# A change to a kernel

A Trainium2 kernel in Tile. Each change is traced through the code before it is run; then its result is given, and at the end why.

## The inputs

The reference program's inputs, by name, type and shape:

~~~text
x: float32 [64, 256, 256]
adj: float32 [64, 256, 256]
L0_gnn_W_ioux: float32 [512, 256]
L0_gnn_b_ioux: float32 [512]
L0_gnn_W_iouh: float32 [512, 256]
L0_gnn_b_iouh: float32 [512]
L0_gnn_W_coux: float32 [256, 256]
L0_gnn_b_coux: float32 [256]
L0_gnn_W_couh: float32 [256, 256]
L0_gnn_b_couh: float32 [256]
L1_gnn_W: float32 [256, 256]
L1_gnn_b: float32 [256]
L2_gnn_Wv: float32 [256, 256]
L2_gnn_bv: float32 [256]
L2_gnn_Wk: float32 [256, 256]
L2_gnn_bk: float32 [256]
L2_gnn_Wq: float32 [256, 256]
L2_gnn_bq: float32 [256]
L2_gnn_Wo: float32 [256, 256]
L2_gnn_bo: float32 [256]
L3_gnn_Wq: float32 [256, 256]
L3_gnn_bq: float32 [256]
L3_gnn_Wk: float32 [256, 256]
L3_gnn_bk: float32 [256]
L3_gnn_Wv: float32 [256, 256]
L3_gnn_bv: float32 [256]
L3_gnn_Wo: float32 [256, 256]
L3_gnn_bo: float32 [256]
~~~

## The kernel

This version passes the check below. Parts that the changes do not touch are left out, as marked.

~~~python
import math
from contextlib import ExitStack
import concourse.bass as bass
import concourse.tile as tile
from concourse import mybir
from concourse.masks import make_identity
from concourse._compat import with_exitstack
F32 = mybir.dt.float32
BF16 = mybir.dt.bfloat16
AF = mybir.ActivationFunctionType
ALU = mybir.AluOpType
AX = mybir.AxisListType
NEG = 9000000000000000.0
EPS = 1e-5
FMAX = 3.0e38
P = 128
def _load_w(nc, pool, w, name):
    t = pool.tile([P, 2, w.shape[1]], F32, name=name)
    nc.scalar.dma_start(t, w.rearrange("(k p) n -> p k n", p=P))
    return t
def _load_row(nc, pool, b, name):
    n = b.shape[0]
    t = pool.tile([P, n], F32, name=name)
    nc.scalar.dma_start(t, b.unsqueeze(0).to_broadcast([P, n]))
    return t
def _load_col(nc, t, b):
    with nc.allow_non_contiguous_dma(reason="bias vector across partitions"):
        nc.scalar.dma_start(t, b.rearrange("(c p) -> p c", p=P))
def _load_wT(nc, tmp, psum, w, ident, dst, name):
    n = w.shape[0] // P
    nat = tmp.tile([P, n, 256], F32, name=f"nat_{name}")
    nc.sync.dma_start(nat, w.rearrange("(c p) d -> p c d", p=P))
    for c in range(n):
        pt = psum.tile([P, 2, P], F32, tag="wt", name=f"wt_{name}_{c}")
        for k in range(2):
            nc.tensor.transpose(pt[:, k, :], nat[:, c, k * P:(k + 1) * P], ident)
        nc.vector.tensor_copy(dst(c), pt)
def _split_bf16(nc, pool, dst, src, name):
    shape = list(src.shape)
    rest = pool.tile(shape, F32, name=f"{name}_rest")
    nc.vector.tensor_copy(rest, src)
    for s in range(3):
        part = pool.tile(shape, BF16, name=f"{name}_{s}")
        nc.vector.tensor_copy(part, rest)
        if s < 2:
            back = pool.tile(shape, F32, name=f"{name}_back{s}")
            nc.vector.tensor_copy(back, part)
            nc.vector.tensor_sub(rest, rest, back)
        nc.sync.dma_start(dst[s:s + 1], part)
def _recurrence(tc, ident, Hd, x, adj, W_ioux, b_ioux, W_iouh, b_iouh, W_coux, b_coux, W_couh, b_couh):
    nc = tc.nc
    B, N, D = x.shape
    T = 32
    NB = N // T
    U = 8
    LAG = U + 1
    W = 2 * T
    GB = 8
    XB = 4
    NG = B // 4
    HB = B // 2
    FAR = (2, 4, 4, 4, 4, 4, 3, 4)
    with ExitStack() as ctx:
        const = ctx.enter_context(tc.tile_pool(name="r_const", bufs=1))
        WxT = const.tile([P, 2, 2, 3, P], F32, name="WxT")
        WhT = const.tile([P, 2, 2, 3, P], F32, name="WhT")
        bias3 = const.tile([3, 2, 3, P], BF16, name="bias3")
        ones3 = const.tile([3, B], BF16, name="ones3")
        tri = const.tile([P, P], F32, name="tri")
        window = [const.tile([P, T], F32, name=f"window{w}") for w in range(2)]
        dinv = const.tile([P, N], F32, name="dinv")
        Hw = const.tile([P, HB, D], F32, name="Hw")
        def ring(lo, hi):
            while lo < hi:
                end = min(hi, (lo // W + 1) * W)
                yield lo, end, lo % W
                lo = end
        with tc.tile_pool(name="r_setup", bufs=1) as tmp, tc.tile_pool(
            name="r_setup_ps", bufs=2, space=bass.MemoryType.PSUM
        ) as tps:
            for WT, wi, wc, s in ((WxT, W_ioux, W_coux, "x"), (WhT, W_iouh, W_couh, "h")):
                _load_wT(nc, tmp, tps, wi, ident, lambda c: WT[:, :, c % 2, c // 2 * 2, :], "i" + s)
                _load_wT(nc, tmp, tps, wc, ident, lambda c: WT[:, :, c, 1, :], "c" + s)
            bx, bh = (tmp.tile([1, 2, 3, P], F32, name=f"bias_{s}") for s in "xh")
            for t, bi, bc in ((bx, b_ioux, b_coux), (bh, b_iouh, b_couh)):
                for g in range(2):
                    nc.scalar.dma_start(
                        t[:, :, 2 * g, :],
                        bi[g * D:(g + 1) * D].rearrange("(c d) -> c d", c=2).unsqueeze(0),
                    )
                nc.scalar.dma_start(t[:, :, 1, :], bc.rearrange("(c d) -> c d", c=2).unsqueeze(0))
            nc.vector.tensor_add(bx, bx, bh)
            _split_bf16(nc, tmp, bias3, bx, "bias")
            span = tmp.tile([W, T // U, U], F32, name="span")
            nc.gpsimd.memset(span, 1.0)
# ... lines 96 to 99 left out
            for w in range(2):
                first = (w * T - W + T // 2) % W
                for lo, hi, at in ring(first, first + W):
                    for g in range(2):
                        nc.sync.dma_start(
                            window[w][g * W + at:g * W + at + hi - lo],
                            span[lo - first:hi - first].rearrange("p a u -> p (a u)"),
                        )
        nc.vector.memset(ones3, 1.0)
        nc.gpsimd.memset(Hw, 0.0)
        nc.gpsimd.memset(tri, 1.0)
# ... lines 111 to 114 left out
        dram = ctx.enter_context(tc.tile_pool(name="r_dram", bufs=2, space=bass.MemoryType.DRAM))
        Us = dram.tile([2, B, N, P], F32, name="Us", bufs=1)
        def x_product(pb, at, A, Xs):
            for jc, (a, xs) in enumerate(zip(A, Xs)):
                nc.tensor.matmul(
                    pb[:, at, :], a, xs, start=(jc == 0), stop=(jc == len(A) - 1)
                )
        def x_out(half, b, ub):
            for c in range(2):
                nc.sync.dma_start(
                    Us[c, b:b + 4, half * P:(half + 1) * P, :].rearrange("b i f -> i b f"),
                    ub[:, :, c * P:(c + 1) * P],
                )
        with tc.tile_pool(name="r_first", bufs=2) as tmp, tc.tile_pool(
            name="r_first_ps", bufs=4, space=bass.MemoryType.PSUM
        ) as tps:
            for g in range(0, B, GB):
                A = tmp.tile([P, 2, GB, P], F32, tag="A", name=f"xA_{g}")
                Xs = tmp.tile([P, 2, GB, D], F32, tag="X", name=f"xX_{g}")
                for jc in range(2):
                    rows = slice(jc * P, (jc + 1) * P)
                    nc.sync.dma_start(A[:, jc], adj[g:g + GB, rows, 0:P].rearrange("b j i -> j b i"))
                    nc.scalar.dma_start(Xs[:, jc], x[g:g + GB, rows, :].rearrange("b j d -> j b d"))
                nc.gpsimd.tensor_mul(
                    A[:, 0], A[:, 0], tri.unsqueeze(1).to_broadcast([P, GB, P])
                )
                for n in range(0, GB, 4):
                    ub = tmp.tile([P, 4, D], F32, tag="ub", name=f"xu_{g}_{n}")
                    for e in range(0, 4, 2):
                        pb = tps.tile([P, 2, D], F32, tag="x", name=f"xp_{g}_{n}_{e}")
                        for q in range(2):
# ... lines 146 to 149 left out
                            )
                        (nc.vector.tensor_copy if e else nc.scalar.copy)(ub[:, e:e + 2, :], pb)
                    x_out(0, g + n, ub)
        blk = ctx.enter_context(tc.tile_pool(name="r_blk", bufs=2))
        stream = ctx.enter_context(tc.tile_pool(name="r_stream", bufs=2))
        work = ctx.enter_context(tc.tile_pool(name="r_work", bufs=2))
        ps = ctx.enter_context(tc.tile_pool(name="r_ps", bufs=1, space=bass.MemoryType.PSUM))
        copies = []
        loads = []
        transfers = {}
        def next_of(queue, n):
            if queue:
                queue.pop(0)(n)
        def copy_later(out, in_, then=None):
            def f(n):
                nc.scalar.copy(out, in_)
                if then:
                    then(n)
            copies.append(f)
        def load_later(out, in_):
            begun = []
            def f(n):
                nc.scalar.dma_start(out, in_)
                begun.append(n)
            loads.append(f)
            return begun
        def at_step(n, f):
            transfers.setdefault(n, []).append(f)
        def base_bank(shape, name):
            return ps.tile(shape, F32, tag="base", name=name, bufs=3)
        def degrees(k):
            R = 4
            HT = T // 2
            deg = work.tile([P, HT], F32, tag="deg", name=f"deg_{k}")
            for r in range(0, HT, R):
                rows = stream.tile([P, R, N], F32, tag="rows", name=f"rows_{k}_{r}", bufs=1)
                for h in range(2):
                    at = k * T + h * HT + r
                    nc.sync.dma_start(rows[h * B:(h + 1) * B], adj[:, at:at + R, :])
                yield
                for e in range(0, R, 2):
# ... lines 191 to 194 left out
            zero = work.tile([P, HT], F32, tag="deg0", name=f"deg0_{k}")
# ... lines 196 to 201 left out
            for h in range(2):
                at = k * T + h * HT
                for c in range(2):
                    nc.sync.dma_start(dinv[c * B:(c + 1) * B, at:at + HT], deg[h * B:(h + 1) * B])
        def sums_in(a):
            sums[a] = ACC = blk.tile([P, U, P], F32, tag="ACC", name=f"ACC_{a}", bufs=4)
            nc.sync.dma_start(
                ACC, Us[:, :, a * U:(a + 1) * U, :].rearrange("c b i f -> (c b) i f")
            )
        def x_side():
            def load(g):
                A = stream.tile([P, XB, P], F32, tag="xA", name=f"xA2_{g}")
                Xs = stream.tile([P, XB, D], F32, tag="xX", name=f"xX2_{g}")
                last = None
                for to, of in ((A, adj[g:g + XB, P:N, P:N]), (Xs, x[g:g + XB, P:N, :])):
                    last = load_later(to, of.rearrange("b j d -> j b d"))
                return A, Xs, last
            def cut(tile, lo, n):
                A, _, last = tile
                while not last:
                    next_of(loads, n)
                nc.gpsimd.tensor_mul(
                    A[:, lo:lo + 2], A[:, lo:lo + 2], tri.unsqueeze(1).to_broadcast([P, 2, P])
                )
# ... lines 226 to 228 left out
            for g in range(0, B, XB):
                A, Xs, last = tiles.pop(0)
                ub = stream.tile([P, 4, D], F32, tag="ub", name=f"xu2_{g}")
# ... lines 232 to 258 left out
        def early_load(got=[]):
            _, k, lo, hi, t = early.pop(0)
            rows = hi - lo
            if t == 0:
                Es[k, lo] = dram.tile([2, NG, 4, T, P], F32, name=f"Es_{k}_{lo}", bufs=1)
            Hs = stream.tile([P, GB, D], F32, tag="Hs", name=f"Hs_{k}_{lo}_{t}", bufs=4)
# ... lines 265 to 267 left out
            if t % 2 == 0:
                A = stream.tile([P, 2 * GB, T], F32, tag="A", name=f"A_{k}_{lo}_{t}")
# ... lines 270 to 273 left out
                got[:] = [A]
            early_in.append((last, k, lo, hi, t, Hs, *got))
        def early_ahead(n):
            if len(early_in) < 4 and early and early[0][0] <= n:
                if early[0][1] * T < P or not x_left:
                    early_load()
        def early_fill(n):
            if early_pb:
                pb, e = early_pb.pop(), 1
            else:
                if not early_in or not all(f and n > f[0] + 1 for f in early_in[0][0]):
                    return False
                _, k, lo, _, t = early_in[0][0:5]
                pb, e = base_bank([P, 2, D], f"early_{k}_{lo}_{t}"), 0
                early_pb.append(pb)
            _, k, lo, hi, t, Hs, A = early_in[0]
            for q in range(4):
                nc.tensor.matmul(
                    pb[q * T:(q + 1) * T, e, :], A[0:hi - lo, t % 2 * GB + e * 4 + q, :],
                    Hs[0:hi - lo, e * 4 + q, :], start=True, stop=True,
                )
            if e:
                early_in.pop(0)
                if t % 2 == 0:
                    early_ub[:] = [stream.tile([P, 4, D], F32, tag="ub", name=f"eu_{k}_{lo}_{t}")]
                ub = early_ub[0]
                def store():
                    for c in range(2):
                        nc.sync.dma_start(
                            Es[k, lo][c, 2 * t - 2:2 * t + 2].rearrange("n q i f -> (q i) n f"),
                            ub[:, :, c * P:(c + 1) * P],
                        )
                copy_later(
                    ub[:, t % 2 * 2:t % 2 * 2 + 2, :], pb,
                    (lambda n: at_step(n + 1, store)) if t % 2 else None,
                )
            return True
        def early_in_part(first):
            k, i = divmod(first, T)
            for (kk, lo), E in Es.items():
                if kk == k:
                    part = blk.tile([P, U, P], F32, tag="early", name=f"early_sb_{first}_{lo}")
                    nc.sync.dma_start(
                        part, E[:, :, :, i:i + U, :].rearrange("c n q i f -> (c n q) i f")
                    )
                    early_parts.append((first, part))
        early_parts = []
        def late_load(k, n=None):
            An = blk.tile([P, HB, U, T // U], F32, tag="An", name=f"An_{k}")
            raw = stream.tile([P, HB, T], F32, tag="raw", name=f"raw_{k}", bufs=1)
            first, last = k * T - W + T // 2, k * T + T // 2
            if first < 0:
                nc.gpsimd.memset(raw, 0.0)
            begun = []
            for lo, hi, at in ring(max(first, 0), last):
                for g in range(2):
                    to = raw[g * W + at:g * W + at + hi - lo]
                    of = adj[g * HB:(g + 1) * HB, lo:hi, k * T:(k + 1) * T].rearrange(
                        "b j i -> j b i"
                    )
                    if n is None:
                        nc.scalar.dma_start(to, of)
                    else:
                        begun.append(load_later(to, of))
            def cut(lo):
                assert all(begun)
                part = raw[:, lo:lo + HB // 4].rearrange("p b (s u) -> p b s u", u=U)
                take = window[k % 2].rearrange("p (s u) -> p s u", u=U).unsqueeze(1)
                nc.gpsimd.tensor_mul(
                    An[:, lo:lo + HB // 4].rearrange("p b u s -> p b s u"), part,
                    take.to_broadcast(list(part.shape)),
                )
            for e in range(4):
                if n is None:
                    cut(e * HB // 4)
                else:
                    at_step(n + 13 + e, lambda e=e: cut(e * HB // 4))
            return An
        def late(first):
            k, i = divmod(first, T)
            An = tables[k]["An"]
            lb = stream.tile([P, NG, D], F32, tag="lb", name=f"lb_{first}", bufs=1)
            Lb = dram.tile([2, NG, 4, U, P], F32, tag="Lb", name=f"Lb_{first}")
            sides[first] = blk.tile([P, U, P], F32, tag="late", name=f"late_sb_{first}", bufs=1)
            def send():
                for c in range(2):
                    nc.sync.dma_start(
                        Lb[c].rearrange("n q u f -> (q u) n f"),
                        lb[i // U::T // U, :, c * P:(c + 1) * P],
                    )
            def receive():
                nc.sync.dma_start(sides[first], Lb.rearrange("c n q u f -> (c n q) u f"))
            def then(n):
                at_step(n, send)
                at_step(n + 1, receive)
            n = yield
            for u in range(0, NG // 2, 2):
                pb = [base_bank([P, 2, D], f"late_{first}_{u}_{g}") for g in range(2)]
                for e in range(2):
                    for q in range(4):
                        for g in range(2):
                            rows = slice(g * W, (g + 1) * W)
                            b = (u + e) * 4 + q
                            nc.tensor.matmul(
                                pb[g][q * T:(q + 1) * T, e, :],
                                An[rows, b].rearrange("p u s -> p (u s)"),
                                Hw[rows, b, :], start=True, stop=True,
                            )
                    if e:
                        for g in range(2):
                            at = g * NG // 2 + u
                            copy_later(
                                lb[:, at:at + 2, :], pb[g],
                                then if g and u + 2 == NG // 2 else None,
                            )
                    n = yield
        def load_S(k):
            S = blk.tile([P, LAG + T, T], F32, tag="S", name=f"S_{k}")
            lag = min(LAG, k * T)
            nc.scalar.dma_start(
                S[0:B, LAG - lag:], adj[:, k * T - lag:(k + 1) * T, k * T:(k + 1) * T]
            )
            if not lag:
                nc.gpsimd.memset(S[:, LAG - 1], 0.0)
            def double():
                nc.sync.dma_start(S[B:, LAG - lag:], S[0:B, LAG - lag:])
            return S, double
        def chain_S(k):
            Sd = blk.tile([P, T], F32, tag="Sd", name=f"Sd_{k}")
            flat = tables[k]["S"].rearrange("p j i -> p (j i)")
            first = (LAG - 1) * T
            nc.vector.tensor_mul(
                Sd, flat[:, first:first + (T - 1) * (T + 1) + 1:T + 1],
                dinv[:, k * T:(k + 1) * T],
            )
            return Sd
        def load_x(a):
            xq = stream.tile([P, U // 2, D], F32, tag="xq", name=f"xq_{a}", bufs=1)
            for h in range(2):
                at = a * U + h * U // 2
                nc.sync.dma_start(xq[h * B:(h + 1) * B], x[:, at:at + U // 2, :])
            return xq
        def flip_x(a, e, xq):
            pt = base_bank([P, 2, 2, P], f"xqT_ps_{a}_{e}")
            for i in range(2):
                for c in range(2):
                    nc.tensor.transpose(
                        pt[:, i, c, :], xq[:, 2 * e + i, c * P:(c + 1) * P], ident
                    )
            t = xqT[a, e] = stream.tile(
                [P, 2, 2, P], F32, tag="xqT", name=f"xqT_{a}_{e}", bufs=4
            )
            copy_later(t, pt)
        def bias_part(G, gates):
            for o in range(2):
                nc.tensor.matmul(
                    G[o * B:(o + 1) * B], ones3, bias3[:, o, gates], start=True, stop=False,
                    skip_group_check=True,
                )
        def x_part(G, n, kc, gates):
            a, u = divmod(n, U)
            h, i = divmod(u, U // 2)
            for o in range(2):
                nc.tensor.matmul(
                    G[o * B:(o + 1) * B], xqT[a, i // 2][:, i % 2, kc, h * B:(h + 1) * B],
                    WxT[:, kc, o, gates], start=False, stop=False, skip_group_check=True,
                )
        def h_part(G, g, hT):
            for kc in range(2):
                for o in range(2):
                    nc.tensor.matmul(
                        G[o * B:(o + 1) * B], hT[:, kc * B:(kc + 1) * B], WhT[:, kc, o, g],
                        start=False, stop=(kc == 1), skip_group_check=True,
                    )
        def flip(src, tag, n):
            pt = ps.tile([P, P], F32, tag="flip", name=f"{tag}_ps_{n}")
            nc.tensor.transpose(pt, src, ident)
            t = new(tag, n)
            nc.scalar.copy(t, pt)
            return t
        def new(tag, n, bufs=2):
            return work.tile([P, P], F32, tag=tag, name=f"{tag}_{n}", bufs=bufs)
        def cell(j, m, count=1):
            a, u = divmod(m, U)
            k, i = divmod(m, T)
            return sums[a][:, u:u + count, :], tables[k]["S"][:, LAG + j - k * T, i:i + count]
        def push(count):
            for _ in range(min(count, len(pushes))):
                m, j = pushes.pop(0)
                acc, s = cell(j, m)
                nc.vector.scalar_tensor_tensor(
                    acc[:, 0, :], keep[:, j % 2, :], s, acc[:, 0, :], ALU.mult, ALU.add
                )
        def flush(lo, hi):
            for lo, hi, at in ring(max(lo, 0), hi):
                for g in range(2):
                    nc.sync.dma_start(
                        Hd[lo:hi, g * HB:(g + 1) * HB, :],
                        Hw[g * W + at:g * W + at + hi - lo],
                    )
        def state(n):
            h = keep[:, n % 2, :]
            nc.vector.tensor_add(h, zcc, keep[:, 2, :])
            hs = new("hs", n, 7)
            nc.scalar.copy(hs, h)
            ring_in.append((n, hs))
            return hs
        def into_ring():
            n, hs = ring_in.pop(0)
            for o in range(2):
                nc.sync.dma_start(Hw[n % W::W, :, o * P:(o + 1) * P], hs[o * B:(o + 1) * B])
        def push_far(j, hs, first, count):
            acc, s = cell(j, first, count)
            tmp = work.tile([P, 4, P], F32, tag="far", name=f"far_{j}_{first}", bufs=1)
            shape = [P, count, P]
            nc.gpsimd.tensor_mul(
                tmp[:, 0:count, :], hs.unsqueeze(1).to_broadcast(shape),
                s.unsqueeze(2).to_broadcast(shape),
            )
            nc.gpsimd.tensor_add(acc, acc, tmp[:, 0:count, :])
        tables = {k: {} for k in range(NB)}
        sums = {}
        sides = {}
        xqT = {}
        pushes = []
        ring_in = []
        for _ in degrees(0):
# ... lines 501 to 503 left out
        tables[0]["Sd"] = chain_S(0)
        tables[0]["An"] = late_load(0)
        for a in range(3):
            sums_in(a)
        xq = {0: load_x(0)}
        for e in range(2):
            flip_x(0, e, xq[0])
            next_of(copies, 0)
        xq[1] = load_x(1)
        rc = ps.tile([P, 2, P], F32, tag="rc", name="rc_0", bufs=2)
        z = ps.tile([P, P], F32, tag="z", name="z_ps_0")
        for G, gates in ((rc, slice(0, 2)), (z, 2)):
            bias_part(G, gates)
            for kc in range(2):
                x_part(G, 0, kc, gates)
        keep = ps.tile([P, 4, P], F32, tag="keep", name="keep")
        xp = new("xp", 0)
        nc.vector.tensor_scalar(xp, sums[0][:, 0, :], dinv[:, 0:1], None, ALU.mult)
        zcc = hs = None
        late_side = background = None
        behind = []
        x_left = x_side()
        next(x_left)
        def fill(side, n):
            try:
                side.send(n)
                return True
            except StopIteration:
                return False
        def fill_early(n):
            nonlocal x_left
            if not early_fill(n):
                for _ in range(2 if p in (6, 7) else 1):
                    if x_left and not fill(x_left, n):
                        x_left = None
        ctx.enter_context(tc.manual_schedule())
        for n in range(N):
            k, i = divmod(n, T)
            p = n % U
            last = n + 1 == N
            xpT = flip(xp, "xpT", n)
            far = []
            if n:
                assert all(j == n - 2 for _, j in pushes)
                hs = state(n - 1)
                end = min((n - 1) // U * U + 2 * U, N)
                to = list(range(n + 1, end))
                near = to[:len(to) - min(FAR[p], len(to) - 1)] if to else []
                far = to[len(near):]
                pushes += [(m, n - 1) for m in near]
                pushes.sort()
                if p == 0:
                    behind = [(n - 1, hs, m, 4) for m in range(end, min(end + U, N), 4)]
                if p > 3:
                    for _ in range(min(2, len(ring_in))):
                        into_ring()
            if p == 0 and U < n + U < N:
                late_side = late(n + U)
                next(late_side)
            r, c = rc[:, 0, :], rc[:, 1, :]
            if p == 0:
                if n + U < N:
                    flip_x(n // U + 1, 0, xq[n // U + 1])
            elif p < 4:
                fill(late_side, n) if late_side else None
            else:
                fill_early(n)
            h_part(r, 0, xpT)
            while pushes and pushes[0][0] == n + 1:
                push(1)
            if not last:
                kk, ii = divmod(n + 1, T)
                ready = new("ready", n)
                nc.gpsimd.tensor_mul(
                    ready, sums[(n + 1) // U][:, (n + 1) % U, :],
                    dinv[:, n + 1:n + 2].to_broadcast([P, P]),
                )
            push(3)
            if far:
                push_far(n - 1, hs, far[0], len(far))
            if behind:
                push_far(*behind.pop(0))
            if p in (3, 4):
                half = slice((p - 3) * U // 2, (p - 2) * U // 2)
                for first, part in early_parts:
                    acc = sums[first // U][:, half]
                    nc.gpsimd.tensor_add(acc, acc, part[:, half])
                if p == 4:
                    early_parts.clear()
            h_part(z, 2, xpT)
            if p < 4:
                for _ in range(2 if p == 0 else 1):
                    fill(late_side, n) if late_side else None
            else:
                fill_early(n)
            nc.scalar.activation(r, r, AF.Sigmoid)
            rx = new("rx", n)
            nc.vector.tensor_mul(rx, r, xp)
            zc = new("zc", n)
            nc.scalar.activation(zc, z, AF.Sigmoid, scale=-1.0)
            nc.scalar.activation(z, z, AF.Sigmoid)
            rT = flip(rx, "rT", n)
            push(1)
            zx = keep[:, 2, :]
            nc.vector.tensor_mul(zx, z, xp)
            if not last:
                rc = ps.tile([P, 2, P], F32, tag="rc", name=f"rc_{n + 1}", bufs=2)
                bias_part(rc, slice(0, 2))
                x_part(rc, n + 1, 0, slice(0, 2))
            h_part(c, 1, rT)
            for _ in range(2 if p == 3 else 1):
                next_of(copies, n)
            if not last:
                Sd = tables[kk]["Sd"][:, ii:ii + 1]
                v = keep[:, 3, :]
                nc.vector.scalar_tensor_tensor(v, zx, Sd, ready, ALU.mult, ALU.add)
                push(4)
                x_part(rc, n + 1, 1, slice(0, 2))
                z = ps.tile([P, P], F32, tag="z", name=f"z_ps_{n + 1}")
                bias_part(z, 2)
                for kc in range(2):
                    x_part(z, n + 1, kc, 2)
            if p == 4 and n + 4 < N:
                flip_x(n // U + 1, 1, xq.pop(n // U + 1))
            nc.scalar.activation(c, c, AF.Tanh)
            zcc = new("zcc", n)
            nc.vector.tensor_mul(zcc, zc, c)
            if not last:
                xp = new("xp", n + 1)
                nc.vector.scalar_tensor_tensor(xp, zcc, Sd, v, ALU.mult, ALU.add)
            next_of(copies, n)
            if p < 4:
                for _ in range(2):
                    next_of(loads, n)
            if p in (5, 6) and n + 8 - p in sides:
                half = slice(0, U // 2) if p == 6 else slice(U // 2, U)
                part = sums[n // U + 1][:, half]
                nc.gpsimd.tensor_add(part, part, sides[n + 8 - p][:, half])
            for f in transfers.pop(n, ()):
                f()
# ... lines 644 to 647 left out
            if p == 5 and n // U + 2 < N // U:
                xq[n // U + 2] = load_x(n // U + 2)
            if i == 20:
                flush(n - 4 - T, n - 4)
# ... lines 652 to 668 left out
def _layers(tc, ident, Hd, x, adj, w1, b1, l2, l3, out):
    nc = tc.nc
    B, N, D = x.shape
    HEADS = 8
    HD = D // HEADS
    G = P // HD
    ISQ = 1.0 / math.sqrt(HD)
    with ExitStack() as ctx:
        const = ctx.enter_context(tc.tile_pool(name="l_const", bufs=1))
        W1T = const.tile([P, 2, D], F32, name="W1T")
        W2 = {n: _load_w(nc, const, l2["W" + n], f"W2{n}") for n in "qkvo"}
        W3 = {n: _load_w(nc, const, l3["W" + n], f"W3{n}") for n in "qkvo"}
        b1_r = _load_row(nc, const, b1, "b1_r")
        b2_r = {n: _load_row(nc, const, l2["b" + n], f"b2{n}_r") for n in "vo"}
        b3_r = _load_row(nc, const, l3["bo"], "b3o_r")
        cols = const.tile([P, 5, 2], F32, name="b_cols")
        for s, b in enumerate((l2["bq"], l2["bk"], l3["bq"], l3["bk"], l3["bv"])):
            _load_col(nc, cols[:, s, :], b)
        mhalf = const.tile([P, 2], F32, name="mhalf")
        nc.gpsimd.memset(mhalf, -0.5)
        with tc.tile_pool(name="l_setup", bufs=1) as tmp, tc.tile_pool(
            name="l_setup_ps", bufs=2, space=bass.MemoryType.PSUM
        ) as tps:
            _load_wT(nc, tmp, tps, w1, ident, lambda c: W1T[:, :, c * P:(c + 1) * P], "w1")
            bv = tmp.tile([P, 2, P], F32, name="bv3")
            nc.vector.tensor_copy(bv, cols[:, 4, :].unsqueeze(2).to_broadcast([P, 2, P]))
            pb = tps.tile([P, D], F32, tag="wt", name="bv3_ps")
            for k in range(2):
                nc.tensor.matmul(pb, bv[:, k, :], W3["o"][:, k, :], start=(k == 0), stop=(k == 1))
            nc.vector.tensor_add(b3_r, b3_r, pb)
        io = ctx.enter_context(tc.tile_pool(name="l_io", bufs=3))
        work = ctx.enter_context(tc.tile_pool(name="l_work", bufs=2))
        small = ctx.enter_context(tc.tile_pool(name="l_small", bufs=8))
        ps = ctx.enter_context(tc.tile_pool(name="l_ps", bufs=2, space=bass.MemoryType.PSUM))
        def norm(y, t):
            mv = small.tile([P, 2, 2], F32, tag="mv", name=f"mv_{t}")
            for c in range(2):
                st = small.tile([P, 6], F32, tag="st", name=f"st_{t}_{c}")
                nc.vector.bn_stats(st, y[:, c, :])
                nc.vector.bn_aggr(mv[:, c, :], st)
            rstd = small.tile([P, 2], F32, tag="rstd", name=f"rstd_{t}")
# ... lines 710 to 716 left out
        def flipped(src, t):
            pt = ps.tile([P, 2, D], F32, tag="tr", name=f"tr_{t}")
            for a in range(2):
                for c in range(2):
                    nc.tensor.transpose(
                        pt[:, a, c * P:(c + 1) * P], src[:, c, a * P:(a + 1) * P], ident
                    )
            return pt
        def flip(src, tag, t, copy, bufs=2):
            dst = work.tile([P, 2, D], F32, tag=tag, name=f"{tag}_{t}", bufs=bufs)
            copy(dst, flipped(src, t))
            return dst
        def product(lhsT, rhs, t):
            pm = ps.tile([P, 2, D], F32, tag="mm", name=f"mm_{t}")
            for c in range(2):
                for k in range(2):
                    nc.tensor.matmul(
                        pm[:, c, :], lhsT[:, k, c * P:(c + 1) * P], rhs[:, k, :],
                        start=(k == 0), stop=(k == 1),
                    )
            return pm
        def rows(b):
            return b.unsqueeze(1).to_broadcast([P, 2, D])
        def softmax_rows(dst, src, neg, c, scale, mx, sums):
            nc.vector.tensor_tensor_reduce(
                out=dst[:, c, :], in0=src[:, c, :], in1=neg[:, c, :], scale=-scale, scalar=FMAX,
                op0=ALU.add, op1=ALU.min, accum_out=mx,
            )
            nc.scalar.activation(
                dst[:, c, :], dst[:, c, :], AF.Exp, bias=mx, scale=-1.0, accum_out=sums
            )
        def layer_1(b, g):
            y = io.tile([P, 2, D], F32, tag="y", name=f"y_{b}", bufs=4)
            nc.sync.dma_start(y, Hd[:, b, :].rearrange("(c p) d -> p c d", p=P))
            xin = io.tile([P, 2, D], F32, tag="xin", name=f"xin_{b}")
            nc.sync.dma_start(xin, x[b].rearrange("(c p) d -> p c d", p=P))
            ad = io.tile([P, 2, N], F32, tag="ad", name=f"ad_{b}", bufs=4)
            nc.sync.dma_start(ad, adj[b].rearrange("(c p) m -> p c m", p=P))
            g["y"], g["ad"] = y, ad
            nc.gpsimd.tensor_add(y, y, xin)
            norm(y, f"0_{b}")
            deg = small.tile([P, 2], F32, tag="deg", name=f"deg_l_{b}")
            nc.vector.tensor_reduce(deg, ad, AX.X, ALU.add)
            some = small.tile([P, 2], F32, tag="some", name=f"some_{b}")
            nc.vector.tensor_scalar(some, deg, 0.0, None, ALU.is_equal)
            dis = small.tile([P, 2], F32, tag="dis", name=f"dis_{b}")
# ... lines 763 to 768 left out
            adT = work.tile([P, 2, N], F32, tag="adT", name=f"adT_{b}")
            for c in range(2):
                nc.scalar.activation(adT[:, c, :], adT_ps[:, c, :], AF.Copy, scale=dis[:, c:c + 1])
            yield
            xT = flip(y, "xT", f"1_{b}", nc.scalar.copy, 3)
            yield
            t_ps = product(xT, W1T, f"t_{b}")
            t = work.tile([P, 2, D], F32, tag="t", name=f"t_{b}")
# ... lines 777 to 779 left out
            r = work.tile([P, 2, D], F32, tag="g", name=f"g_{b}")
# ... lines 781 to 785 left out
        def layer_2(b, g):
            y, ad = g["y"], g["ad"]
            neg = work.tile([P, 2, N], F32, tag="neg2", name=f"neg2_{b}")
            nc.gpsimd.tensor_scalar(neg, ad, -1.0, NEG, ALU.add, ALU.mult)
            neg3 = work.tile([P, 2, N], F32, tag="neg3", name=f"neg3_{b}")
# ... lines 791 to 795 left out
            for s, n in enumerate("qk"):
                pm = product(W2[n], xT, f"2{n}_{b}")
                m = work.tile([P, 2, N], F32, tag=n + "2", name=f"{n}2_{b}")
# ... lines 799 to 803 left out
            sm = work.tile([P, 2, N], F32, tag="sm2", name=f"sm2_{b}")
            nc.vector.tensor_mul(sm, s_ps, ad)
            mx = small.tile([P, 2], F32, tag="mx2", name=f"mx2_{b}")
            sums = small.tile([P, 2], F32, tag="sums2", name=f"sums2_{b}")
# ... lines 808 to 812 left out
            v = work.tile([P, 2, D], F32, tag="v2", name=f"v2_{b}")
# ... lines 814 to 819 left out
            oT = work.tile([P, 2, N], F32, tag="oT2", name=f"oT2_{b}")
# ... lines 821 to 823 left out
            f = work.tile([P, 2, D], F32, tag="f2", name=f"f_{b}")
# ... lines 825 to 831 left out
        def layer_3(b, g):
# ... lines 833 to 836 left out
            for s, n in enumerate("qk"):
                pm = product(W3[n], xT, f"3{n}_{b}")
                m = work.tile([P, 2, N], F32, tag=n + "3", name=f"{n}3_{b}")
# ... lines 840 to 846 left out
            oT = work.tile([P, 2, N], F32, tag="oT3", name=f"oT3_{b}")
            for hc in range(2):
                s_ps = [
                    ps.tile([P, 2, N], F32, tag=f"sc{i}", name=f"s3_{b}_{hc}_{i}", bufs=1)
# ... lines 851 to 860 left out
                if hc == 0:
                    v_ps = product(xT, W3["v"], f"3v_{b}")
                    v = work.tile([P, 2, D], F32, tag="v3", name=f"v3_{b}")
                    nc.vector.tensor_copy(v, v_ps)
                mx = small.tile([P, G, 2], F32, tag="mx3", name=f"mx3_{b}_{hc}")
                sums = small.tile([P, 2, G], F32, tag="sums3", name=f"sums3_{b}_{hc}")
                pT = []
                for i in range(G):
                    sm = work.tile([P, 2, N], F32, tag="sm3", name=f"sm3_{b}_{hc}_{i}", bufs=4)
# ... lines 870 to 881 left out
                rw = work.tile([P, 2, G, HD], F32, tag="rw", name=f"rw_{b}_{hc}")
                nc.gpsimd.tensor_copy(rw, sums.unsqueeze(3).to_broadcast([P, 2, G, HD]))
                r_ps = ps.tile([P, N], F32, tag="tr", name=f"tr_r_{b}_{hc}")
# ... lines 885 to 888 left out
                rT = work.tile([P, N], F32, tag="rT", name=f"rT_{b}_{hc}")
                nc.scalar.copy(rT, r_ps)
                o_ps = ps.tile([P, N], F32, tag="mm", name=f"o3_{b}_{hc}")
# ... lines 892 to 917 left out
def kernel_body(ctx: ExitStack, tc: tile.TileContext, ins, out):
    nc = tc.nc
    x, adj = ins["x"], ins["adj"]
    B, N, D = x.shape
    main = ctx.enter_context(tc.tile_pool(name="main", bufs=1))
    dram = ctx.enter_context(tc.tile_pool(name="dram", bufs=1, space=bass.MemoryType.DRAM))
    ident = main.tile([P, P], F32, name="ident")
    make_identity(nc, ident)
    Hd = dram.tile([N, B, D], F32, name="Hd")
# ... lines 927 to 936 left out
_INS = [
# ... lines 938 to 944 left out
_OUT = ((64, 256, 256), "float32")
def kernel(**inputs):
# ... lines 947 to 953 left out
    for name in _INS:
        a = _np.ascontiguousarray(inputs[name])
        arrays[f"in_{name}_dram"] = a
        ins[name] = nc.dram_tensor(
            f"in_{name}_dram", a.shape, _mybir.dt.from_np(a.dtype), kind="ExternalInput"
        ).ap()
    out = nc.dram_tensor(
# ... lines 961 to 967 left out
~~~

## The check

Each version is built for the chip and then run in the instruction-level simulator with its race detector on. The run must end, and the outputs must be finite and agree with the reference within bounds. A version can fail by a data race, a semaphore race, a deadlock, NaN or inf, wrong values, a read of memory that it has not written, or a refusal by the build. The simulator fills memory that was never written with NaN and refuses most reads of bytes that still belong to an earlier tile. Tile gives a tile its slot at its first write; tiles of one tag take their slots in the order in which the code first writes them, while other ready work may be reordered; a deadlock over slots is found when the kernel is built.

## Change 1, to the kernel above

~~~diff
--- before.py
+++ after.py
@@ -65,7 +65,7 @@
         WxT = const.tile([P, 2, 2, 3, P], F32, name="WxT")
         WhT = const.tile([P, 2, 2, 3, P], F32, name="WhT")
         bias3 = const.tile([3, 2, 3, P], BF16, name="bias3")
-        ones3 = const.tile([3, B], BF16, name="ones3")
+        ones3 = const.tile([3, 2 * B], BF16, name="ones3")
         tri = const.tile([P, P], F32, name="tri")
         window = [const.tile([P, T], F32, name=f"window{w}") for w in range(2)]
         dinv = const.tile([P, N], F32, name="dinv")
@@ -410,8 +410,7 @@
         def load_x(a):
             xq = stream.tile([P, U // 2, D], F32, tag="xq", name=f"xq_{a}", bufs=1)
             for h in range(2):
-                at = a * U + h * U // 2
-                nc.sync.dma_start(xq[h * B:(h + 1) * B], x[:, at:at + U // 2, :])
+                nc.sync.dma_start(xq[h * B:(h + 1) * B], x[:, a * U + h:(a + 1) * U:2, :])
             return xq
         def flip_x(a, e, xq):
             pt = base_bank([P, 2, 2, P], f"xqT_ps_{a}_{e}")
@@ -424,19 +423,31 @@
                 [P, 2, 2, P], F32, tag="xqT", name=f"xqT_{a}_{e}", bufs=4
             )
             copy_later(t, pt)
-        def bias_part(G, gates):
+        def x_pair(n, kc):
+            a, u = divmod(n, U)
+            for o in range(2):
+                r = RT[:, n // 2 % 2, o].rearrange("p h b -> p (h b)")
+                if kc == 0:
+                    nc.tensor.matmul(
+                        r, bias3[:, o, 0], ones3, start=True, stop=False, skip_group_check=True
+                    )
+                nc.tensor.matmul(
+                    r, WxT[:, kc, o, 0], xqT[a, u // 4][:, u // 2 % 2, kc, :], start=False,
+                    stop=False, skip_group_check=True,
+                )
+        def bias_part(G, g):
             for o in range(2):
                 nc.tensor.matmul(
-                    G[o * B:(o + 1) * B], ones3, bias3[:, o, gates], start=True, stop=False,
+                    G[o * B:(o + 1) * B], ones3[:, 0:B], bias3[:, o, g], start=True, stop=False,
                     skip_group_check=True,
                 )
-        def x_part(G, n, kc, gates):
+        def x_part(G, n, kc, g):
             a, u = divmod(n, U)
-            h, i = divmod(u, U // 2)
             for o in range(2):
                 nc.tensor.matmul(
-                    G[o * B:(o + 1) * B], xqT[a, i // 2][:, i % 2, kc, h * B:(h + 1) * B],
-                    WxT[:, kc, o, gates], start=False, stop=False, skip_group_check=True,
+                    G[o * B:(o + 1) * B],
+                    xqT[a, u // 4][:, u // 2 % 2, kc, u % 2 * B:(u % 2 + 1) * B],
+                    WxT[:, kc, o, g], start=False, stop=False, skip_group_check=True,
                 )
         def h_part(G, g, hT):
             for kc in range(2):
@@ -445,12 +456,14 @@
                         G[o * B:(o + 1) * B], hT[:, kc * B:(kc + 1) * B], WhT[:, kc, o, g],
                         start=False, stop=(kc == 1), skip_group_check=True,
                     )
-        def flip(src, tag, n):
-            pt = ps.tile([P, P], F32, tag="flip", name=f"{tag}_ps_{n}")
-            nc.tensor.transpose(pt, src, ident)
-            t = new(tag, n)
-            nc.scalar.copy(t, pt)
-            return t
+        def r_part(n, xpT):
+            for o in range(2):
+                for kc in range(2):
+                    nc.tensor.matmul(
+                        RT[:, n // 2 % 2, o, n % 2, :], WhT[:, kc, o, 0],
+                        xpT[:, kc * B:(kc + 1) * B], start=False, stop=(kc == 1),
+                        skip_group_check=True,
+                    )
         def new(tag, n, bufs=2):
             return work.tile([P, P], F32, tag=tag, name=f"{tag}_{n}", bufs=bufs)
         def cell(j, m, count=1):
@@ -510,12 +523,16 @@
             flip_x(0, e, xq[0])
             next_of(copies, 0)
         xq[1] = load_x(1)
-        rc = ps.tile([P, 2, P], F32, tag="rc", name="rc_0", bufs=2)
-        z = ps.tile([P, P], F32, tag="z", name="z_ps_0")
-        for G, gates in ((rc, slice(0, 2)), (z, 2)):
-            bias_part(G, gates)
+        Tz = ps.tile([P, 2, P], F32, name="Tz")
+        z = Tz[:, 1, :]
+        RT = ps.tile([P, 2, 2, 2, B], F32, name="RT")
+        c = ps.tile([P, P], F32, tag="c", name="c_0", bufs=2)
+        for G, g in ((c, 1), (z, 2)):
+            bias_part(G, g)
             for kc in range(2):
-                x_part(G, 0, kc, gates)
+                x_part(G, 0, kc, g)
+        for kc in range(2):
+            x_pair(0, kc)
         keep = ps.tile([P, 4, P], F32, tag="keep", name="keep")
         xp = new("xp", 0)
         nc.vector.tensor_scalar(xp, sums[0][:, 0, :], dinv[:, 0:1], None, ALU.mult)
@@ -541,7 +558,9 @@
             k, i = divmod(n, T)
             p = n % U
             last = n + 1 == N
-            xpT = flip(xp, "xpT", n)
+            nc.tensor.transpose(Tz[:, 0, :], xp, ident)
+            xpT = new("xpT", n)
+            nc.scalar.copy(xpT, Tz[:, 0, :])
             far = []
             if n:
                 assert all(j == n - 2 for _, j in pushes)
@@ -560,7 +579,6 @@
             if p == 0 and U < n + U < N:
                 late_side = late(n + U)
                 next(late_side)
-            r, c = rc[:, 0, :], rc[:, 1, :]
             if p == 0:
                 if n + U < N:
                     flip_x(n // U + 1, 0, xq[n // U + 1])
@@ -568,7 +586,7 @@
                 fill(late_side, n) if late_side else None
             else:
                 fill_early(n)
-            h_part(r, 0, xpT)
+            r_part(n, xpT)
             while pushes and pushes[0][0] == n + 1:
                 push(1)
             if not last:
@@ -591,44 +609,48 @@
                 if p == 4:
                     early_parts.clear()
             h_part(z, 2, xpT)
+            if not last:
+                c_next = ps.tile([P, P], F32, tag="c", name=f"c_{n + 1}", bufs=2)
+                bias_part(c_next, 1)
+                x_part(c_next, n + 1, 0, 1)
+            r = RT[:, n // 2 % 2, :, n % 2, :]
+            nc.scalar.activation(r, r, AF.Sigmoid)
+            rT = new("rT", n)
+            nc.vector.tensor_mul(
+                rT.rearrange("p (o b) -> p o b", o=2), r, xpT.rearrange("p (o b) -> p o b", o=2)
+            )
+            zc = new("zc", n)
+            nc.scalar.activation(zc, z, AF.Sigmoid, scale=-1.0)
+            nc.scalar.activation(z, z, AF.Sigmoid)
+            push(1)
+            zx = keep[:, 2, :]
+            nc.vector.tensor_mul(zx, z, xp)
+            h_part(c, 1, rT)
+            for _ in range(2 if p == 3 else 1):
+                next_of(copies, n)
             if p < 4:
                 for _ in range(2 if p == 0 else 1):
                     fill(late_side, n) if late_side else None
             else:
                 fill_early(n)
-            nc.scalar.activation(r, r, AF.Sigmoid)
-            rx = new("rx", n)
-            nc.vector.tensor_mul(rx, r, xp)
-            zc = new("zc", n)
-            nc.scalar.activation(zc, z, AF.Sigmoid, scale=-1.0)
-            nc.scalar.activation(z, z, AF.Sigmoid)
-            rT = flip(rx, "rT", n)
-            push(1)
-            zx = keep[:, 2, :]
-            nc.vector.tensor_mul(zx, z, xp)
-            if not last:
-                rc = ps.tile([P, 2, P], F32, tag="rc", name=f"rc_{n + 1}", bufs=2)
-                bias_part(rc, slice(0, 2))
-                x_part(rc, n + 1, 0, slice(0, 2))
-            h_part(c, 1, rT)
-            for _ in range(2 if p == 3 else 1):
-                next_of(copies, n)
             if not last:
                 Sd = tables[kk]["Sd"][:, ii:ii + 1]
                 v = keep[:, 3, :]
                 nc.vector.scalar_tensor_tensor(v, zx, Sd, ready, ALU.mult, ALU.add)
                 push(4)
-                x_part(rc, n + 1, 1, slice(0, 2))
-                z = ps.tile([P, P], F32, tag="z", name=f"z_ps_{n + 1}")
+                x_part(c_next, n + 1, 1, 1)
                 bias_part(z, 2)
                 for kc in range(2):
                     x_part(z, n + 1, kc, 2)
+            if n // 2 * 2 + 2 < N:
+                x_pair(n // 2 * 2 + 2, n % 2)
             if p == 4 and n + 4 < N:
                 flip_x(n // U + 1, 1, xq.pop(n // U + 1))
             nc.scalar.activation(c, c, AF.Tanh)
             zcc = new("zcc", n)
             nc.vector.tensor_mul(zcc, zc, c)
             if not last:
+                c = c_next
                 xp = new("xp", n + 1)
                 nc.vector.scalar_tensor_tensor(xp, zcc, Sd, v, ALU.mult, ALU.add)
             next_of(copies, n)
~~~

### Trace

1. The diff in order.
   - `ones3` grows from [3, 64] to [3, 128] BF16.
   - `load_x` puts even time rows in partitions 0-63 and odd ones in 64-127.
   - `x_pair` is new: it writes bias and x part of the r gate for two steps into `RT`.
   - `bias_part` and `x_part` take one gate and new `xqT` indices.
   - `flip` goes and `r_part` comes, writing r transposed into `RT`.
   - Tags `rc`, `z` and `flip` go. `Tz` [P, 2, P], `RT` [P, 2, 2, 2, B] and tag `c` (bufs=2) come.
   - In the step, the transpose of `xp` goes to `Tz[:, 0, :]` and z lives in `Tz[:, 1, :]`. `rT` is made directly by a vector multiply, and `c_next`, `x_pair` and a moved `fill` block are added.

2. PSUM space. `base` takes 3 banks, `Tz` 1, `RT` 1, `c` 2, `keep` 1: 8 in all. `RT` holds 2·2·2·64·4 = 2048 bytes, exactly one bank; `Tz` holds 1024 bytes, padded to one. It fits. SBUF changes by 128 bytes for `ones3` and loses the `rx` tiles, so no shortage arises there.

3. Are the new x indices right? `x[:, a*U+h:(a+1)*U:2, :]` gives 4 rows for each h. Row i' is time a·8+h+2i', and `flip_x` puts it in `xqT[a, i'//2][:, i'%2]` with columns h·64+b. For u=5, `x_part` takes `xqT[a,1][:, 0, kc, 64:128]`, which is i'=2, h=1, time 5. For u=0 and u=7 the same arithmetic gives i'=0, h=0 and i'=3, h=1. The mapping is right.

4. Does `xqT` exist before `x_pair` reads it? At p=6, n=6 the call is `x_pair(8, 0)`, reading `xqT[1, 0]`, which `flip_x(1, 0, ...)` queued at n=0 and whose copy has been popped by then. At n=10 the call is `x_pair(12, 0)`, reading `xqT[1, 1]`, queued at p=4 of n=4. At n=254, `254+2 < 256` is false and nothing is issued. Four slots hold two groups of two, so the old group is kept through p=7. Reads are covered.

5. Operand shapes. `bias3[:, o, 0]` is [3, 128] stationary and `ones3` [3, 128] moving, so the output is [128, 128] and fits `r`. The memset of `ones3` covers the wider tile. `r_part` has M=128 and N=64. The multiply for `rT` has `r` in PSUM and `xpT` in SBUF, so only one PSUM input. Column o·64+b of `xpT` is feature chunk o of batch b, matching `RT[:, pair, o, n%2, b]`. Legal and consistent in layout.

6. Do engines meet in one bank unordered? `Tz` is one tile: ScalarE copies out of half 0, then `h_part(z, ...)` writes half 1. `RT` is one tile too: the Sigmoid, the multiply and the later `x_pair` share it. The bank-level dependency tracking within a tensor makes any pair on two engines wait, and the two TensorE writes complete in program order. `c` and `c_next` sit in separate banks; the slot of `c_{n+1}` was released after the Tanh and multiply of step n-1, which do not depend on step n. Neither a collision nor a circular wait follows.

7. Which written bits does each `start=True` clear? The Trainium skill's PSUM page states that on trn2 the first matmul of a group clears the bits, not the data, of the whole 2 KiB bank over every quadrant it writes, and a matmul without the flag overwrites wherever the bit is clear. Before the change, `rc` was opened by one matmul over both gates for each 64-partition half, and z had its own bank. The two halves o=0 and o=1 lie in different quadrants, so neither cleared the other.

8. `x_pair(0, 0)` by hand. For o=0, the bias matmul has `start=True` and writes all 128 partitions of `RT[:, 0, 0]`; WxT kc=0 then adds, leaving bias + x0 with bits set. For o=1, the bias matmul to `RT[:, 0, 1]` has `start=True` again, also on 128 partitions of the same bank. It clears the bits of `RT[:, 0, 0]`, whose group is still open. `x_pair(0, 1)` then issues WxT kc=1 into `RT[:, 0, 0]` with `start=False`; the bit is clear, so it overwrites. Bias and the kc=0 half of x are lost for feature chunk 0, already before n=0.

9. The next trip makes it worse. At n=0, `r_part(0, xpT)` adds to `RT[:, 0, o, 0, :]`. At the end of that step `x_pair(2, 0)` writes `RT[:, 1, 0]` and `RT[:, 1, 1]`, both with `start=True`, clearing the bits of `RT[:, 0, :, 1, :]`, which step 1 still needs. At n=1, `r_part` for kc=0 overwrites them and kc=1 adds: r at step 1 is only the recurrent product, without bias or x. The same occurs at every odd step, for instance n=101, where `x_pair(102, 0)` of n=100 did the clearing. At n=255 the preceding even step has no `x_pair`, so only the o=0 loss of step 8 remains.

10. Does z in `Tz` survive? At the end of step n, `bias_part(z, 2)` and two `x_part` calls leave the z group open. Step n+1 starts with `nc.tensor.transpose(Tz[:, 0, :], xp, ident)` into the same bank, all quadrants. The printed lines do not show the flag of a transpose. If it starts a group, as is usual for a single product, it clears the bits of z, and `h_part(z, 2, xpT)` overwrites bias and x. This is a second likely fault of the same kind, but the finding does not need it.

11. Could the loss become NaN, or be refused? All overwritten elements receive finite products, and sigmoid and tanh bound the state. `skip_group_check=True` is on the matmuls of `RT`, so a check of open groups is waived there. Memory is written before every read. The result stays finite.

12. Lines left out (`degrees`, `early_load` parts and others) do not touch `RT` or `Tz` in what is printed. Ranking: the lost accumulation in `RT` is met first and holds on every schedule, since TensorE order is fixed; the z loss follows. r gates without bias and x shift all later states, so the forecast is finite output that disagrees with the reference. The remaining doubt is how widely the simulator clears the bits.

Verdict before the run: it gives wrong values (chance of passing: 9 in 100).

### Result

The version read memory that it had not written, or went out of bounds.

~~~text
RuntimeError: Attempt to read data for sbuf tensor late_sb_16_1166 (id: 165) accessed memory that's potentially conflicting with
  - xX_56_452 (line 133, id: 58)
~~~

## Trying a fix

The message says that a read of `late_sb_16` met bytes still held by `xX_56`, so the read preceded the tile's first write. Steps n=13 and 14 read `sides[16]`; `receive` writes it. `late(16)` needs eight sends, the last in the second fill slot at n=11, queuing two copies. Before the change that slot preceded the pops: three queued copies met three pops, so `then(11)` put `receive` at the end of n=12. The change moved the slot below the middle pops, which find one copy; one remains after n=11. Its pop at n=12 makes `then(12)` put `receive` at the end of n=13, after the read. The repair lets the pops follow the fill again. Moving the pops keeps the fill behind `h_part(c, 1, rT)`, as the change wanted.

~~~diff
--- before.py
+++ after.py
@@ -627,6 +627,4 @@
             nc.vector.tensor_mul(zx, z, xp)
             h_part(c, 1, rT)
-            for _ in range(2 if p == 3 else 1):
-                next_of(copies, n)
             if p < 4:
                 for _ in range(2 if p == 0 else 1):
@@ -634,4 +632,6 @@
             else:
                 fill_early(n)
+            for _ in range(2 if p == 3 else 1):
+                next_of(copies, n)
             if not last:
                 Sd = tables[kk]["Sd"][:, ii:ii + 1]
~~~

Fills and pops return to their old order, so the last copy of `late(16)` leaves at n=11 and `receive` is issued at n=12, before the reads. The three `base` banks are claimed and released as in the passing kernel, so no new wait on slots arises. The open risk is the fault of steps 8 to 10: if the simulator clears bits over a whole bank, `RT` and perhaps z lose sums, and wrong values follow. Chance of passing: 40 in 100.

The patched version gave wrong values.

~~~text
output 0 (64, 256, 256): relative error 6.365e-02 (under 2e-2 is asked for); farthest at (55, 155, 245): 0.4984356760978699 for 0.047440025955438614
~~~

### A second try, on top of the first

The first fault is gone: the run now ends, and the fault of steps 8 to 10 that it hid shows. The message gives only the error, 6.365e-02 against 2e-2, and the farthest element with its two values, so the lines must name the loss. In `x_pair`, the `start=True` for o=1 clears the bits of o=0 in the one bank of `RT`, and the next pair's clears those of the pending odd step; later matmuls overwrite bias and x. In `Tz`, z's bias and x are opened a step early, and the transpose of `xp` into the same bank likely clears their bits. `RT` gets an opening that clears nothing; with all eight banks taken, zeros written first and `start=False` serve on set and clear bits alike. z gets its whole group after the transpose, just before `h_part(z, 2, xpT)`.

~~~diff
--- before.py
+++ after.py
@@ -426,9 +426,11 @@
         def x_pair(n, kc):
             a, u = divmod(n, U)
+            if kc == 0:
+                nc.vector.memset(RT[:, n // 2 % 2], 0.0)
             for o in range(2):
                 r = RT[:, n // 2 % 2, o].rearrange("p h b -> p (h b)")
                 if kc == 0:
                     nc.tensor.matmul(
-                        r, bias3[:, o, 0], ones3, start=True, stop=False, skip_group_check=True
+                        r, bias3[:, o, 0], ones3, start=False, stop=False, skip_group_check=True
                     )
                 nc.tensor.matmul(
@@ -528,8 +530,7 @@
         RT = ps.tile([P, 2, 2, 2, B], F32, name="RT")
         c = ps.tile([P, P], F32, tag="c", name="c_0", bufs=2)
-        for G, g in ((c, 1), (z, 2)):
-            bias_part(G, g)
-            for kc in range(2):
-                x_part(G, 0, kc, g)
+        bias_part(c, 1)
+        for kc in range(2):
+            x_part(c, 0, kc, 1)
         for kc in range(2):
             x_pair(0, kc)
@@ -609,4 +610,7 @@
                 if p == 4:
                     early_parts.clear()
+            bias_part(z, 2)
+            for kc in range(2):
+                x_part(z, n, kc, 2)
             h_part(z, 2, xpT)
             if not last:
@@ -640,7 +644,4 @@
                 push(4)
                 x_part(c_next, n + 1, 1, 1)
-                bias_part(z, 2)
-                for kc in range(2):
-                    x_part(z, n + 1, kc, 2)
             if n // 2 * 2 + 2 < N:
                 x_pair(n // 2 * 2 + 2, n % 2)
~~~

No matmul into `RT` clears bits any more, and each pair starts from zeros, so bias, x and recurrent products add up. The z group opens and closes between two transposes; its clearing of `Tz` leaves the transposed data in place. `xqT` is read for z at most one step later, well before its slot is reused. Banks stay at eight. The risk is a simulator objection to a group without `start=True`, or another index fault behind these sums. Chance of passing: 83 in 100.

The patched version passed the check.

The passing run bears out the three mends together. The first try's run bears out the fill order alone; the `RT` zeros and the moved z group were not run apart, and z's loss rests on a transpose flag that is not printed. The faults are cured, not hidden, though the patched version was not run on a chip. It gives up issuing z's bias and x a step early and adds a vector write per pair.

## Why change 1 failed

Two rules decide. By the code's queue arithmetic a pop on an empty queue is lost, and `transfers` run at the end of a step; the old order of fill before pops protected the read. A chip would be harmed as well: the add is issued before the load and takes stale data (not run). By the Trainium skill's PSUM page, zeros under `start=False` are right whether a bit is set or clear.

The trace in hindsight. Step 1 listed the "moved `fill` block", but no later step visited it. Step 11 then asserted "Memory is written before every read" without following `copies`, `then` and `transfers`. An empty queue at n=8 follows for the old version from its passing, since its nine pops from n=8 to 11 had to serve nine copies; a leftover copy in the new order would not bring the last copy forward. The count takes it that the left-out lines 644 to 647 neither queue nor pop copies.

Step 12 ranked the `RT` loss as met first. Wrong values show only in the final comparison, while this read stops the run at step 13 of the loop. Steps 7 to 9 hold by the Trainium skill's PSUM page, and the first try's run agrees with them: with the read mended, the values were wrong. The patched version passes with the clearing in `RT` gone. Step 10's doubt about z stays open, since its mend came in the same patch and the flag of the transpose is not printed.

To carry over. When a change moves a producer past a pop of a software queue, recount queue depth step by step, counting pops on an empty queue as lost, up to the transfer it triggers and the first read of that tile.
